# A change to a kernel

A Trainium2 kernel in raw Bass. Each change is traced through the code before it is run; then its result is given, and at the end why.

## The inputs

The reference program's inputs, by name, type and shape:

~~~text
x: float32 [100000, 32]
src: int32 [50000]
dst: int32 [50000]
edge_type_86: int32 [50000]
L0_gnn_W: float32 [32, 32]
L0_gnn_att_src: float32 [32]
L0_gnn_att_dst: float32 [32]
L0_gnn_bias: float32 [32]
L1_gnn_W1_l: float32 [64, 32]
L1_gnn_W1_r: float32 [64, 32]
L1_gnn_b1: float32 [64]
L1_gnn_W2_l: float32 [32, 64]
L1_gnn_W2_r: float32 [32, 64]
L1_gnn_b2: float32 [32]
L2_gnn_W1: float32 [32, 128]
L2_gnn_b1: float32 [128]
L2_gnn_W2: float32 [128, 32]
L2_gnn_b2: float32 [32]
L3_gnn_weight: float32 [16, 32, 32]
L3_gnn_w_comp: float32 [86, 16]
L3_gnn_self_loop_weight: float32 [32, 32]
L3_gnn_A1_w: float32 [32, 32]
L3_gnn_A1_b: float32 [32]
L3_gnn_A2_w: float32 [32, 32]
L3_gnn_A2_b: float32 [32]
L3_gnn_rel_emb: float32 [86, 32]
~~~

## The kernel

This version passes the check below. Parts that the changes do not touch are left out, as marked.

~~~python
import concourse.bass as bass
from concourse import mybir
from contextlib import ExitStack
f32 = mybir.dt.float32
i32 = mybir.dt.int32
ALU = mybir.AluOpType
ACT = mybir.ActivationFunctionType
AX = mybir.AxisListType
P = 128
F = 32
N, E = 100000, 50000
C = 28
Q = C // 4
EC = 14
ET = EC * C
EPAD = P * ET
NC = 28
NT = NC * C
NPAD = P * NT
# ... lines 20 to 25 left out
CW = CON + 1
NREL, NB = 86, 16
RT = 3 * F + NB
EPS = 1e-5
NEG = -1.0e38
def bc_feat(ap, n=F):
    return ap.unsqueeze(2).to_broadcast([ap.shape[0], ap.shape[1], n])
def bc_tile(ap, n):
    return ap.unsqueeze(1).to_broadcast([ap.shape[0], n, ap.shape[1]])
def dve_norm(nc, dve, w, x, out, T, n, done=None, lo=0, hi=F, meanwhile=(None, None)):
    nc.vector.tensor_reduce(w.stat[:, 0, 0:T], x, AX.X, ALU.add)
    dve.drain()
    nc.vector.scalar_tensor_tensor(out=w.xc[:, 0:T, :], in0=bc_feat(w.stat[:, 0, 0:T]), scalar=-1.0 / F,
# ... lines 39 to 42 left out
    nc.vector.tensor_reduce(w.stat[:, 1, 0:T], w.sq[:, 0:T, :], AX.X, ALU.add).then_inc(w.summed, 1)
# ... lines 44 to 46 left out
    nc.vector.reciprocal(w.stat[:, 3, 0:T], w.stat[:, 2, 0:T])
    dve.drain()
    last = nc.vector.scalar_tensor_tensor(out=out, in0=w.xc[:, 0:T, lo:hi], scalar=0.0,
                                          in1=bc_feat(w.stat[:, 3, 0:T], hi - lo), op0=ALU.max, op1=ALU.mult)
    if done is not None:
        last.then_inc(done, 1)
    else:
        dve.drain()
def act_norm(nc, act, w, T, n):
    act_square(nc, act, w, T, n)
    act_root(nc, act, w, T, n)
def act_square(nc, act, w, T, n):
    act.wait_ge(w.centered, n + (w.base + 1))
    nc.scalar.activation(w.sq[:, 0:T, :], w.xc[:, 0:T, :], ACT.Square).then_inc(w.squared, 1)
def act_root(nc, act, w, T, n):
    act.wait_ge(w.summed, n + (w.base + 1))
    nc.scalar.activation(w.stat[:, 2, 0:T], w.stat[:, 1, 0:T], ACT.Sqrt, bias=w.eps[:, 0:1],
                         scale=1.0 / F).then_inc(w.rooted, 1)
def pool_wait(g, pool, *waits):
    for sem, value in waits:
        pool.wait_ge(sem, value)
    pool.sem_inc(g.pool_steps, 1)
class Norm:
    def __init__(self, nc, ctx, g, stage, T, norms):
        self.xc = ctx.enter_context(nc.sbuf_tensor(f"{stage}_xc", [P, T, F], f32))
        self.sq = ctx.enter_context(nc.sbuf_tensor(f"{stage}_sq", [P, T, F], f32))
        self.stat = ctx.enter_context(nc.sbuf_tensor(f"{stage}_stat", [P, 4, T], f32))
        self.eps = g.eps
        self.centered, self.squared, self.summed, self.rooted = g.norm_sems
# ... lines 76 to 79 left out
def pe_quads(nc, pt, src, ident, nquads, done):
    for q in range(nquads):
        last = nc.tensor.transpose(pt[:, q * P:(q + 1) * P], src[:, 4 * q:4 * q + 4, :].rearrange("p t f -> p (t f)"),
                                   ident)
    last.then_inc(done, 1)
def stage_setup(nc, g):
    with ExitStack() as ctx:
        sb = lambda name, shape, dt=f32: ctx.enter_context(nc.sbuf_tensor(name, shape, dt))
        dwin = sb("dst_windows", [P, 3, ET], i32)
        dwf = sb("dst_windows_f", [P, 3, ET])
        endf = sb("end_index_f", [P, ET])
        endi = sb("end_index", [P, ET], i32)
        att4 = sb("att_cols", [F, 3])
        wT = sb("W_T", [F, F])
        pw = ctx.enter_context(nc.psum_tensor("p_watt", [P, 512], f32))
        pa = ctx.enter_context(nc.psum_tensor("p_all", [P, 512], f32))
# ... lines 96 to 100 left out
        def _(sp):
            for k in range(3):
                sp.dma_start(dwin[:, k, :], g.dst_flat[k:k + EPAD].rearrange("(p t) -> p t", t=ET)).then_inc(dst_loaded, 16)
# ... lines 104 to 108 left out
            def load(dst, src):
                nonlocal n
                n += 1
                sp.dma_start(dst, src).then_inc(loaded, 16)
            for j in range(4):
                load(g.w0[F * j:F * (j + 1), F * j:F * (j + 1)], g.W)
                r, jj = j // 2, j % 2
                load(g.w1l[F * j:F * (j + 1), r, HID1 * jj:HID1 * (jj + 1)], g.W1_lT)
                load(g.w1r[F * j:F * (j + 1), r, HID1 * jj:HID1 * (jj + 1)], g.W1_rT)
            for jj in range(2):
                k = HID1 * jj
                load(g.w1gr[k:k + HID1, k:k + F], g.W2_lT)
                load(g.w1gr[k:k + HID1, k + F:k + 2 * F], g.W2_rT)
                load(g.b1col[k:k + HID1, 0:1], g.L1_b1.unsqueeze(1))
            load(g.bias0[:], g.bias.partition_broadcast(P))
            load(g.b1out[:], g.L1_b2.partition_broadcast(P))
# ... lines 125 to 129 left out
        def _(pool):
            nc.gpsimd.memset(g.ident[:], 0.0)
            nc.gpsimd.memset(g.before[:], 1.0)
            pool.drain()
            nc.gpsimd.affine_select(out=g.ident[:], in_=g.ident[:], compare_op=ALU.not_equal, fill=1.0, base=0,
# ... lines 135 to 142 left out
        def _(dve):
            dve.sem_inc(g.scatter_sems[3], 2)
# ... lines 145 to 153 left out
            nc.vector.tensor_tensor(g.same[:], dwf[:, 1, :], dwf[:, 0, :], ALU.is_equal)
            nc.vector.tensor_tensor(g.more[:], dwf[:, 1, :], dwf[:, 2, :], ALU.is_equal)
            dve.drain()
            nc.vector.tensor_scalar(g.end[:], g.more[:], -1.0, 1.0, ALU.mult, ALU.add)
            nc.vector.tensor_tensor_scan(g.pre[:], g.same[:], g.same[:], 1.0, ALU.mult, ALU.mult)
            nc.vector.tensor_tensor_scan(g.suf[:, ::-1], g.more[:, ::-1], g.more[:, ::-1], 1.0, ALU.mult, ALU.mult)
            nc.vector.tensor_scalar(endf[:], g.more[:], float(OUTSIDE), None, ALU.mult)
# ... lines 161 to 174 left out
        def _(pe):
            pe.wait_ge(att_sum, 1)
            for k in range(3):
                last = nc.tensor.matmul(pw[:, k * F:(k + 1) * F], att4[:, k:k + 1].to_broadcast([F, P]), wT[:], start=True, stop=True)
            last.then_inc(watt_done, 1)
            pe.wait_ge(flags, 2)
            pe.wait_ge(ident_set, 1)
            nc.tensor.matmul(pa[0:CARRY, 0:P], g.pre[:, ET - 1:ET].to_broadcast([P, CARRY]), g.ident[:], start=True, stop=True)
            nc.tensor.matmul(pa[0:CARRY, P:2 * P], g.suf[:, 0:1].to_broadcast([P, CARRY]), g.ident[:], start=True,
                             stop=True).then_inc(all_done, 1)
    stage_carry(nc, g, "deg", [g.deg[:, ET - 1:ET]])
# ... lines 186 to 193 left out
def stage_carry(nc, g, stage, parts, reverse=False, greatest=False):
    n = sum(p.shape[1] for p in parts)
    with ExitStack() as ctx:
# ... lines 197 to 199 left out
        pr = ctx.enter_context(nc.psum_tensor(f"{stage}_prow", [n, P], f32))
        pc = ctx.enter_context(nc.psum_tensor(f"{stage}_pcol", [P, n], f32))
# ... lines 202 to 226 left out
        def _(pe):
            pe.wait_ge(copied, now)
            nc.tensor.transpose(pr[:], own[:], g.ident[:]).then_inc(turned, 1)
            pe.wait_ge(scanned, now)
            nc.tensor.transpose(pc[:], row[:, 1:P + 1] if reverse else row[:, 0:P], g.ident[0:n, 0:n]).then_inc(back, 1)
def stage_first_gather(nc, g):
    st = "s1"
    with ExitStack() as ctx:
        sb = lambda name, shape, dt=f32: ctx.enter_context(nc.sbuf_tensor(f"{st}_{name}", shape, dt))
        pb = lambda name: ctx.enter_context(nc.psum_tensor(f"{st}_{name}", [P, 1024], f32))
        S = lambda name: g.sem(f"{st}_{name}")
        w = Norm(nc, ctx, g, st, C, 12 * PAIRS)
        ring = sb("ring", [P, 2, 2, C, F])
        idx = sb("idx", [P, 2, 2, C], i32)
# ... lines 241 to 250 left out
        idx_here = [S("idx_here0"), S("idx_here1")]
        rows = [S("rows0"), S("rows1")]
        x0_here = [S("x0_here0"), S("x0_here1")]
        ring_free, h_edge_ready = S("ring_free"), S("h_edge_ready")
        h0_ready, h1_ready, turned, turned_sb = S("h0_ready"), S("h1_ready"), S("turned"), S("turned_sb")
        w_done, hid_done, hid_sb, gr_done = S("w_done"), S("hid_done"), S("hid_sb"), S("gr_done")
        x1_ready, x2_ready, stored, dense_free = S("x1_ready"), S("x2_ready"), S("stored"), S("dense_free")
# ... lines 258 to 261 left out
        def cols(t, k, n=C * F):
            return t.rearrange("(p t) f -> p (t f)", p=P)[:, bass.ds(k * (C * F), n)]
        @block.sync
        def _(sp):
            def load_idx(c, a):
                sp.dma_start(idx[:, a, 0, :], g.src[:, bass.ds(c * C, C)]).then_inc(idx_here[a], 16)
                sp.dma_start(idx[:, a, 1, :], g.dst[:, bass.ds(c * C, C)]).then_inc(idx_here[a], 16)
            def load_x(k, b):
                sp.dma_start(x0[:, b].rearrange("p t f -> p (t f)"), cols(g.x, k)).then_inc(x0_here[b], 16)
            sp.sem_inc(dense_free, 2)
# ... lines 272 to 274 left out
            def turn(i, more):
                for a in range(2):
                    for m in range(2):
# ... lines 278 to 280 left out
                        if more or a == 0:
# ... lines 282 to 286 left out
                        sp.sem_inc(dense_free, 1)
                    if more:
# ... lines 289 to 305 left out
        def _(dve):
# ... lines 307 to 331 left out
            def edge_dots(c):
# ... lines 333 to 340 left out
                nc.vector.scalar_tensor_tensor(out=g.e_edge[:, bass.ds(c * C, C)], in0=dots[:, 3, :], scalar=0.2,
                                               in1=dots[:, 3, :], op0=ALU.mult, op1=ALU.max)
                nc.vector.scalar_tensor_tensor(out=g.e_self[:, bass.ds(c * C, C)], in0=dots[:, 2, :], scalar=0.2,
# ... lines 344 to 352 left out
            def step(i, a, more):
# ... lines 354 to 359 left out
                if more:
                    node_a(0, c + 2, n0 + 4)
                edge_norm(i, a, 1, n0 + (5 if more else 4))
# ... lines 363 to 372 left out
        def _(act):
            act.sem_inc(ring_free, 2)
# ... lines 375 to 381 left out
            def keep_edges(c, a):
                act.wait_ge(h_edge_ready, c + 1)
                nc.scalar.copy(g.agg[:, bass.ds(c * C, C), :], hedge[:, 0:C, :])
                nc.scalar.copy(g.xd[:, bass.ds(c * C, C), :], ring[:, a, 1])
# ... lines 386 to 398 left out
            def step(i, a, more):
# ... lines 400 to 408 left out
                if more:
                    act_norm(nc, act, w, C, n0 + 4)
                hidden(k + 1)
                act_norm(nc, act, w, C, n0 + (5 if more else 4))
                if more:
# ... lines 414 to 423 left out
        def _(pe):
            def project(k):
                pe.wait_ge(h0_ready, k + 1)
                pe_quads(nc, pT, hd[:, 0], g.ident[:], Q, turned)
                pe.wait_ge(turned_sb, k * 2 + 1)
                for q in range(Q):
                    last = nc.tensor.matmul(pW[:, q * P:(q + 1) * P], tsb[:, q * P:(q + 1) * P], g.w0[:], start=True, stop=True)
                last.then_inc(w_done, 1)
            def second_layer(k):
                pe.wait_ge(h1_ready, k + 1)
                pe_quads(nc, pT, hd[:, 1], g.ident[:], Q, turned)
                pe.wait_ge(turned_sb, k * 2 + 2)
                for half in range(2):
                    if half:
                        pe.wait_ge(hid_sb, k * 2 + 1)
                    for s in range(Q):
                        r = half * Q + s
                        last = nc.tensor.matmul(pH[:, s * P:(s + 1) * P], g.w1r[:, r % 2, :],
                                                tsb[:, (r // 2) * P:(r // 2 + 1) * P], start=True, stop=True)
                    last.then_inc(hid_done, 1)
                for half in range(2):
                    pe.wait_ge(hid_sb, k * 2 + (half + 1))
                    for s in range(Q):
                        last = nc.tensor.matmul((pG, pH)[half][:, s * P:(s + 1) * P], hid[:, half, s * P:(s + 1) * P], g.w1gr[:],
                                                start=True, stop=True)
                    last.then_inc(gr_done, 1)
# ... lines 450 to 454 left out
def stage_softmax(nc, g):
    with ExitStack() as ctx:
        sb = lambda name: ctx.enter_context(nc.sbuf_tensor(f"sm_{name}", [P, ET], f32))
# ... lines 458 to 467 left out
        stage_carry(nc, g, "sm_max", [most[:, ET - 1:ET]], greatest=True)
        with ExitStack() as inner:
            block = inner.enter_context(nc.Block())
            @block.vector
            def _(dve):
# ... lines 473 to 477 left out
                nc.vector.tensor_tensor_scan(top[:, ::-1], g.more[:, ::-1], most[:, ::-1], 0.0, ALU.mult, ALU.add)
        stage_carry(nc, g, "sm_back", [top[:, 0:1]], reverse=True)
        less, raised = g.sem("sm_less"), g.sem("sm_raised")
        with ExitStack() as inner:
            block = inner.enter_context(nc.Block())
            @block.vector
            def _(dve):
# ... lines 485 to 491 left out
                nc.vector.tensor_tensor(g.agg[:], g.agg[:], bc_feat(g.e_edge[:]), ALU.mult)
# ... lines 493 to 500 left out
        stage_carry(nc, g, "sm_sum", [g.agg[:, ET - 1, :], g.rden[:, ET - 1:ET]])
# ... lines 502 to 513 left out
class Scatter:
    def __init__(self, nc, ctx, g, stage, width=F):
        self.rows = ctx.enter_context(nc.sbuf_tensor(f"{stage}_out_rows", [P, 2, C, width], f32))
        self.idx = ctx.enter_context(nc.sbuf_tensor(f"{stage}_out_idx", [P, 2, C], i32))
# ... lines 518 to 529 left out
def sp_scatter(g, sp, s):
    def load(c, a):
        sp.dma_start(s.idx[:, a, :], g.end_index[:, bass.ds(c * C, C)]).then_inc(s.idx_here[a], 16)
    load(0, 0)
    load(1, 1)
    with sp.Fori(0, PAIRS - 1) as i:
        for a in range(2):
            s.wait_done(sp, i, a)
            sp.sem_inc(s.free, 1)
            load(i * 2 + (a + 2), a)
    for a in range(2):
        s.wait_done(sp, PAIRS - 1, a)
        sp.sem_inc(s.free, 1)
# ... lines 543 to 553 left out
def dve_true_sum(nc, dve, g, tmp, c, lo=0, hi=F):
    part = bass.ds(c * C, C)
    nc.vector.tensor_tensor(tmp, bc_tile(g.carry[:, lo:hi], C), bc_feat(g.pre[:, part], hi - lo), ALU.mult)
# ... lines 557 to 559 left out
def stage_scatter_x1(nc, g):
    st = "s2"
    with ExitStack() as ctx:
# ... lines 563 to 566 left out
        tsb = ctx.enter_context(nc.sbuf_tensor("s2_z_T", [P, Q * P], f32))
        pT = ctx.enter_context(nc.psum_tensor("s2_pT", [P, 1024], f32))
        pW = ctx.enter_context(nc.psum_tensor("s2_pW", [P, 1024], f32))
# ... lines 570 to 578 left out
        def _(dve):
            with dve.Fori(0, PAIRS) as i:
                for a in range(2):
                    c = i * 2 + a
                    part = bass.ds(c * C, C)
                    dve_norm(nc, dve, w, g.xd[:, part, :], hd[:], C, c)
                    nc.vector.tensor_tensor(hd[:], hd[:], bc_feat(g.e_self[:, part]), ALU.mult)
                    dve_true_sum(nc, dve, g, z[:], c)
                    nc.vector.tensor_tensor(z[:], z[:], bc_feat(g.rden[:, part]), ALU.mult)
# ... lines 588 to 596 left out
        def _(act):
            with act.Fori(0, PAIRS) as i:
                for a in range(2):
# ... lines 600 to 604 left out
                    nc.scalar.copy(g.xd[:, bass.ds(c * C, C), :], s.rows[:, a])
        @block.tensor
        def _(pe):
            with pe.Fori(0, PAIRS) as i:
                for a in range(2):
                    c = i * 2 + a
                    pe.wait_ge(z_ready, c + 1)
                    pe_quads(nc, pT, z, g.ident[:], Q, turned)
                    pe.wait_ge(turned_sb, c + 1)
                    for q in range(Q):
                        o = pW[:, q * P:(q + 1) * P]
                        last = nc.tensor.matmul(o, tsb[:, q * P:(q + 1) * P], g.w0[:], start=True, stop=True)
                    last.then_inc(w_done, 1)
def stage_gather(nc, g, st, table, norm, lo=0, hi=F, beside=None, radial=None):
    K = hi - lo
    NORMS = 3 if radial is not None else 1
    with ExitStack() as ctx:
        w = Norm(nc, ctx, g, st, C, NORMS * EC) if norm else None
        sb = lambda name, shape, dt=f32: ctx.enter_context(nc.sbuf_tensor(f"{st}_{name}", shape, dt))
        ring = sb("ring", [P, 2, C, F])
        idx = sb("idx", [P, 2, C], i32)
# ... lines 626 to 635 left out
        def _(sp):
            def load(c, a):
                sp.dma_start(idx[:, a, :], g.src[:, bass.ds(c * C, C)]).then_inc(idx_here[a], 16)
            def load_nodes(k, m):
                sp.dma_start(node[:, m].rearrange("p t f -> p (t f)"),
                             table.rearrange("(p t) f -> p (t f)", p=P)[:, bass.ds(k * (C * F), C * F)]).then_inc(nodes_here[m], 16)
# ... lines 642 to 645 left out
            load(0, 0)
            load(1, 1)
# ... lines 648 to 652 left out
            with sp.Fori(0, PAIRS - 1) as i:
                for a in range(2):
                    sp.wait_ge(rows[a], i * ONCE + ONCE)
                    load(i * 2 + (a + 2), a)
# ... lines 657 to 673 left out
        def _(dve):
            dve.sem_inc(ring_free, 2)
# ... lines 676 to 679 left out
            with dve.Fori(0, PAIRS) as i:
                for a in range(2):
                    c = i * 2 + a
                    part = bass.ds(c * C, C)
                    if radial is not None:
                        for m in range(2):
                            dve.wait_ge(nodes_here[m], c * 16 + 16)
                            dve_norm(nc, dve, w, node[:, m], radial[:, bass.ds(c * (2 * C) + m * C, C), :], C,
# ... lines 688 to 701 left out
        def _(act):
            act.sem_inc(run_free, 2)
            with act.Fori(0, PAIRS) as i:
                for a in range(2):
# ... lines 706 to 709 left out
                    nc.scalar.copy(g.agg[:, bass.ds(c * C, C), 0:K], run[:, a]).then_inc(run_free, 1)
# ... lines 711 to 731 left out
class LateWeights:
    def __init__(self, nc, ctx, third_ctx, g):
        self.nc, self.g, self.n = nc, g, 0
        sb = lambda name, shape: ctx.enter_context(nc.sbuf_tensor(name, shape, f32))
# ... lines 736 to 740 left out
    def dve(self, dve):
# ... lines 742 to 745 left out
        for f in range(CON):
            nc.vector.tensor_tensor_scan(g.con[:, ::-1, f], g.more[:, ::-1], g.con[:, ::-1, f], 0.0, ALU.mult, ALU.add)
# ... lines 748 to 750 left out
    def load(self, sp, dst, src):
        sp.dma_start(dst, src).then_inc(self.loaded, 16)
        self.n += 16
    def sp(self, sp):
# ... lines 755 to 757 left out
        sp.dma_start(g.relrow[:, 0:F], g.A1_b.partition_broadcast(NREL)).then_inc(self.rel_loaded, 16)
        sp.dma_start(self.a2b[:], g.A2_b.partition_broadcast(NREL)).then_inc(self.rel_loaded, 16)
        self.load(sp, g.w2out[:], g.L2_W2)
        self.load(sp, g.b2col[:], g.L2_b1.unsqueeze(1))
        sp.wait_ge(self.padded, 1)
        for j in range(4):
            rows = slice(F * j, F * (j + 1))
            self.load(sp, g.b2out[rows, :], g.L2_b2.unsqueeze(1))
            self.load(sp, g.w2in[rows, j, :], g.L2_W1)
            self.load(sp, g.w3[rows, j, :], g.weight)
            self.load(sp, g.w3x[rows, j, 0:F], g.slw)
            self.load(sp, g.w3x[rows, j, F:2 * F], g.A1_wT)
            self.load(sp, g.w3y[rows, j, 0:F], g.A2_wT)
    def sp_end(self, sp):
        sp.wait_ge(self.loaded, self.n)
def stage_scatter_g(nc, g):
    st = "s4"
    with ExitStack() as ctx:
        sb = lambda name, shape: ctx.enter_context(nc.sbuf_tensor(f"{st}_{name}", shape, f32))
        pb = lambda name: ctx.enter_context(nc.psum_tensor(f"{st}_{name}", [P, 1024], f32))
        S = lambda name: g.sem(f"{st}_{name}")
# ... lines 779 to 781 left out
        tsb, hid = sb("T", [P, 2, Q * P]), sb("hid_T", [P, 2, Q * P])
        pT, pU, pH, pG = pb("pT"), pb("pU"), pb("pH"), pb("pG")
        ready, turned, turned_sb, hid_done, hid_sb, gr_done = (
            S(x) for x in ("ready", "turned", "turned_sb", "hid_done", "hid_sb", "gr_done"))
# ... lines 786 to 793 left out
        def _(dve):
            def front(c):
                dve_true_sum(nc, dve, g, tmp[:], c)
                dve.wait_ge(turned, c * 2 + 2)
                nc.vector.tensor_tensor(mean[:], tmp[:], bc_feat(g.rdeg[:, bass.ds(c * C, C)]), ALU.mult).then_inc(ready, 1)
                dve_norm(nc, dve, w, g.xd[:, bass.ds(c * C, C), :], hd[:], C, c, ready)
            def back(c, a):
                nc.vector.tensor_tensor(g.xd[:, bass.ds(c * C, C), :], g.xd[:, bass.ds(c * C, C), :],
# ... lines 802 to 804 left out
                for half in range(2):
                    H = C // 2
                    part = bass.ds(c * C + half * H, H)
# ... lines 808 to 812 left out
            dve.sem_inc(turned, 2)
# ... lines 814 to 839 left out
        def _(pe):
            with pe.Fori(0, EC) as c:
                pe.wait_ge(ready, c * 2 + 1)
                pe_quads(nc, pT, mean, g.ident[:], Q, turned)
                pe.wait_ge(ready, c * 2 + 2)
                pe_quads(nc, pU, hd, g.ident[:], Q, turned)
                pe.wait_ge(turned_sb, c * 2 + 2)
                s.wait_ready(pe, c - 1)
                for half in range(2):
                    if half:
                        pe.wait_ge(hid_sb, c * 2 + 1)
                    for k in range(Q):
# ... lines 852 to 855 left out
                        last = nc.tensor.matmul(o, g.w1r[:, r % 2, :], tsb[:, 1, q], start=False, stop=True)
                    last.then_inc(hid_done, 1)
                for half in range(2):
                    pe.wait_ge(hid_sb, c * 2 + (half + 1))
                    for k in range(Q):
                        last = nc.tensor.matmul((pG, pH)[half][:, k * P:(k + 1) * P], hid[:, half, k * P:(k + 1) * P],
                                                g.w1gr[:], start=True, stop=True)
                    last.then_inc(gr_done, 1)
def stage_scatter_x2(nc, g):
    st = "s6"
    with ExitStack() as ctx:
        w = Norm(nc, ctx, g, st, C, EC)
        s = Scatter(nc, ctx, g, st)
        tmp = ctx.enter_context(nc.sbuf_tensor("s6_mean", [P, C, F], f32))
        block = ctx.enter_context(nc.Block())
        @block.sync
        def _(sp):
            sp_scatter(g, sp, s)
        @block.gpsimd
        def _(pool):
            pool_scatter(nc, g, pool, s, g.X2)
        @block.vector
        def _(dve):
            with dve.Fori(0, PAIRS) as i:
                for a in range(2):
                    c = i * 2 + a
                    part = bass.ds(c * C, C)
                    dve_true_sum(nc, dve, g, tmp[:], c)
                    nc.vector.tensor_tensor(tmp[:], tmp[:], bc_feat(g.rdeg[:, part]), ALU.mult)
                    dve.drain()
                    s.wait_free(dve, c)
                    nc.vector.tensor_tensor(s.rows[:, a], g.xd[:, part, :], tmp[:], ALU.add)
                    dve.drain().then_inc(s.ready, 1)
                    dve_norm(nc, dve, w, s.rows[:, a], tmp[:, :, CON:F], C, c, lo=CON, hi=F)
                    nc.vector.tensor_tensor(g.con[:, part, :], tmp[:, :, CON:F], bc_feat(g.end[:, part], CON), ALU.mult)
                    dve.drain()
        @block.scalar
        def _(act):
            with act.Fori(0, PAIRS) as i:
                for a in range(2):
                    act_norm(nc, act, w, C, i * 2 + a)
def stage_symmetric(nc, g):
    st = "s8"
    with ExitStack() as ctx:
# ... lines 900 to 907 stand in the diff
        add = sb("add_rows", [P, 2, C, CW])
# ... lines 909 to 917 stand in the diff
        tables = (g.sum_a, g.sum_b)
        PER = 16 * C
        LAG = 2
        @block.sync
        def _(sp):
# ... lines 923 to 948 stand in the diff
        @block.gpsimd
        def _(pool):
            nc.gpsimd.iota(trash_i[:], pattern=[[0, 1]], base=NPAD, channel_multiplier=1)
            pool.drain()
            nc.gpsimd.tensor_copy(trash[:], trash_i[:])
            pool.drain().then_inc(trash_set, 1)
            with pool.Fori(0, PAIRS) as i:
                for a in range(2):
                    c = i * 2 + a
                    s.wait_idx(pool, i, a)
                    s.wait_ready(pool, c)
                    pool_wait(g, pool)
                    for n in range(C + LAG):
                        if n < C:
                            pool.indirect_dma_start(
                                out=g.sum_dst, out_offset=bass.IndirectOffsetOnAxis(ap=s.idx[:, a, n:n + 1], axis=0),
                                in_=s.rows[:, a, n, :], in_offset=None, bounds_check=NPAD - 1, oob_is_err=False,
                            ).then_inc(s.done[a], 16)
                        t = n - LAG
                        if t < 0:
                            continue
                        if t == 0:
                            pool_wait(g, pool, (idx_ready, c + 1), (add_ready, c + 1))
                        b, turn = t % 2, (a * C + t) // 2
                        if turn:
                            pool_wait(g, pool, (added[b], i * PER + 16 * turn))
                        elif b == 0:
                            pool_wait(g, pool, (add_free, i * 2 + 2))
                        pool.indirect_dma_start(
                            out=tables[b], out_offset=bass.IndirectOffsetOnAxis(ap=aidx[:, a, t:t + 1], axis=0),
                            in_=add[:, a, t, :], in_offset=None, bounds_check=NTRASH - 1, oob_is_err=True,
                            compute_op=ALU.add,
# ... lines 981 to 987 stand in the diff
            with dve.Fori(0, PAIRS) as i:
# ... lines 989 to 994 stand in the diff
                    dve.drain().then_inc(s.ready, 1)
                    nc.vector.tensor_tensor(val[:, :, 0:CON], bc_tile(g.carry_back[:, 0:CON], C),
# ... lines 997 to 1008 stand in the diff
                    dve.drain()
                    nc.vector.tensor_scalar(srcf[:], srcf[:], trash[:, 0:1], None, ALU.subtract)
                    dve.drain()
                    nc.vector.scalar_tensor_tensor(out=srcf[:], in0=rank[:], scalar=0.0, in1=srcf[:], op0=ALU.is_equal,
# ... lines 1013 to 1025 stand in the diff
                    for t in range(C):
                        last = nc.tensor.matmul(pS[:, t * CW:(t + 1) * CW], eq[:, t, :], val[:, t, :], start=True, stop=True)
                    last.then_inc(summed, 1)
                pe.wait_ge(add_ready, i * 2 + 2)
        @block.scalar
        def _(act):
            with act.Fori(0, PAIRS) as i:
                for a in range(2):
                    c = i * 2 + a
                    act.wait_ge(summed, c + 1)
                    act.wait_ge(add_free, c + 1)
                    nc.scalar.copy(add[:, a].rearrange("p t w -> p (t w)"), pS[:, 0:C * CW]).then_inc(add_ready, 1)
def stage_third_layer(nc, g):
    st = "s9"
    with ExitStack() as ctx:
        sb = lambda name, shape: ctx.enter_context(nc.sbuf_tensor(f"{st}_{name}", shape, f32))
        S = lambda name: g.sem(f"{st}_{name}")
        W = C * F
        x2 = sb("x2", [P, 4, C, F])
        x3 = sb("x3", [P, 2, C, F])
        sums = sb("sums", [P, 2, 3, C, CW])
        deg = sb("deg", [P, C])
        comb = sb("combined", [P, C, F])
        tsb = sb("T", [P, 2, W])
        hid = sb("hid_T", [P, 8, 512])
        osb = sb("out_T", [P, W])
        pb = lambda name, n=1: ctx.enter_context(nc.psum_tensor(f"{st}_{name}", [P, 512 * n], f32))
        pH, pO = [pb(f"pH{n}") for n in range(4)], pb("pO", 2)
        PARTS = ((0, 512), (512, W - 512))
        here = [S("here0"), S("here1")]
        turned, hid_done, hid_sb, out_done, out_sb, out_used, x3_ready, x3_free, stored = (
            S(x) for x in ("turned", "hid_done", "hid_sb", "out_done", "out_sb", "out_used", "x3_ready", "x3_free", "stored"))
        block = ctx.enter_context(nc.Block())
        TURNS = NC // 4
        assert NC % 4 == 0
        def cols(t, k, width):
            return t[0:NPAD, :].rearrange("(p t) f -> p (t f)", p=P)[:, bass.ds(k * (C * width), C * width)]
        @block.sync
        def _(sp):
            def load(k, m):
                b = m % 2
                sp.dma_start(x2[:, m].rearrange("p t f -> p (t f)"), cols(g.X2, k, F)).then_inc(here[b], 16)
                for j, table in enumerate((g.sum_dst, g.sum_a, g.sum_b)):
                    sp.dma_start(sums[:, b, j].rearrange("p t f -> p (t f)"), cols(table, k, CW)).then_inc(here[b], 16)
            def step(k, m, ahead):
                sp.wait_ge(x3_ready, k + 1)
                if ahead:
                    load(k + 4, m)
                sp.dma_start(cols(g.out, k, F), x3[:, m % 2].rearrange("p t f -> p (t f)")).then_inc(stored, 16)
                sp.wait_ge(stored, k * 16 + 16)
                sp.sem_inc(x3_free, 1)
            sp.sem_inc(x3_free, 2)
            load(0, 0)
            load(1, 1)
            for m in (2, 3):
                sp.wait_ge(turned, m - 1)
                load(m, m)
# ... lines 1083 to 1088 left out
        def _(dve):
            def first(k, m, pair, start=False):
                b = m % 2
                dve.wait_ge(here[b], pair * 64 + 64)
# ... lines 1093 to 1098 left out
                nc.vector.tensor_copy(comb[:, :, 0:CON], g.radial[:, bass.ds(k * C, C), :])
                dve.drain()
                nc.vector.tensor_tensor(comb[:, :, CON:F], sums[:, b, 0, :, 0:CON], bc_feat(deg[:], CON), ALU.mult)
# ... lines 1102 to 1146 left out
        def _(pe):
# ... lines 1148 to 1156 left out
            def out(k, part):
                c0, width = PARTS[part]
                pe.wait_ge(hid_sb, k * 8 + (part * 4 + 4))
                for j in range(4):
                    last = nc.tensor.matmul(pO[F * j:F * (j + 1), c0:c0 + width], g.w2out[:], hid[:, part * 4 + j, 0:width],
                                            start=True, stop=True)
                return last
            def step(k, b, start=False, more=True):
# ... lines 1165 to 1169 left out
                if more:
# ... lines 1171 to 1177 left out
            step(NC - 1, 1, more=False)
def stage_relations(nc, g):
    st = "s10"
    with ExitStack() as ctx:
        sb = lambda name, shape, dt=f32: ctx.enter_context(nc.sbuf_tensor(f"{st}_{name}", shape, dt))
        pb = lambda name, n=1: ctx.enter_context(nc.psum_tensor(f"{st}_{name}", [P, 512 * n], f32))
        S = lambda name: g.sem(f"{st}_{name}")
        w = Norm(nc, ctx, g, st, C, 2 * EC)
        ring = sb("ring", [P, 2, 2, C, F])
        idx = sb("idx", [P, 2, 2, C], i32)
        h = (sb("h", [P, C, F]), w.xc)
        etype = sb("etype", [NREL, C * P], i32)
# ... lines 1190 to 1199 left out
        idx_here, rows = [S("idx_here0"), S("idx_here1")], [S("rows0"), S("rows1")]
        (ring_free, type_here, h_ready, hot_ready, turned, turned_sb, rel_done, rel_sb, bases_done, bases_used,
         scored, squashed, run_ready, run_free) = (S(x) for x in (
# ... lines 1203 to 1208 left out
        def _(sp):
            def load_idx(c, a):
                sp.dma_start(idx[:, a, 0, :], g.src[:, bass.ds(c * C, C)]).then_inc(idx_here[a], 16)
                sp.dma_start(idx[:, a, 1, :], g.dst[:, bass.ds(c * C, C)]).then_inc(idx_here[a], 16)
            def load_type(c, first=False):
                if not first:
                    sp.wait_ge(rel_done, c * Q)
                sp.dma_start(etype[:], g.etype_rows[bass.ds(c * (C * P), C * P)].partition_broadcast(NREL)).then_inc(type_here, 16)
# ... lines 1217 to 1237 left out
        def _(dve):
# ... lines 1239 to 1242 left out
            def one_hot(c):
                dve.wait_ge(type_here, c * 16 + 16)
                nc.vector.tensor_scalar(onehot, etype[:], g.relid[:, 0:1], None, ALU.is_equal).then_inc(hot_ready, 1)
            def pairs(c, a, ds):
                for d in ds:
# ... lines 1248 to 1251 left out
                    nc.vector.tensor_tensor(bases[:, d % 2], pX[d % 2][:].rearrange("p (t o b) -> p t o b", t=2, b=NB),
                                            rel[:, a, ts, RT - NB:RT].unsqueeze(2).to_broadcast([P, 2, F, NB]), ALU.mult)
                    dve.drain().then_inc(bases_used, 1)
                    nc.vector.tensor_reduce(msg[:, ts, :], bases[:, d % 2], AX.X, ALU.add)
            def messages(c, a, more):
                part = bass.ds(c * C, C)
# ... lines 1258 to 1263 left out
                nc.vector.tensor_tensor(rel[:, a, :, 0:F], rel[:, a, :, 0:F], bc_feat(g.end[:, part]), ALU.mult)
                if more:
                    one_hot(c + 1)
                dve.wait_ge(squashed, c + 1)
                nc.vector.tensor_tensor(msg[:], msg[:], bc_feat(att[:, 1, :]), ALU.mult)
# ... lines 1269 to 1296 left out
        def _(act):
# ... lines 1298 to 1302 left out
            def keep_rows(c, a):
                nc.scalar.copy(g.xd[:, bass.ds(c * C, C), :], ring[:, a, 1])
# ... lines 1305 to 1312 left out
            def keep_sums(c):
                act.wait_ge(run_ready, c + 1)
                nc.scalar.copy(g.agg[:, bass.ds(c * C, C), :], run[:]).then_inc(run_free, 1)
# ... lines 1316 to 1328 left out
            act.sem_inc(run_free, 1)
            act.sem_inc(ring_free, 2)
# ... lines 1331 to 1347 left out
        def _(pe):
            def quads(c):
                for k in range(2):
                    pe.wait_ge(h_ready, c * 2 + (k + 1))
                    pe_quads(nc, pT, h[k], g.ident[:], Q, turned)
                    pe.wait_ge(turned_sb, c * 2 + (k + 1))
            def body(c, start):
                pe.wait_ge(hot_ready, c + 1)
                for q in range(Q):
# ... lines 1357 to 1362 left out
                    for j in range(4):
                        t = 4 * q + j
                        last = nc.tensor.matmul(o[:, j, F:RT], onehot[:, t * P:(t + 1) * P], g.relrow[:], start=False,
                                                stop=(j == 3))
                    last.then_inc(rel_done, 1)
                    for d in (2 * q, 2 * q + 1):
                        if d > 1 or not start:
                            pe.wait_ge(bases_used, c * D + (d - 1))
                        for j in range(2):
                            last = nc.tensor.matmul(pX[d % 2][:, j * 512:(j + 1) * 512], tsb[:, 0, quad],
                                                    g.w3[:, (2 * d + j) % 4, :], start=True, stop=True)
                        last.then_inc(bases_done, 1)
            quads(0)
            body(0, True)
            with pe.Fori(1, EC) as c:
                quads(c)
                body(c, False)
def stage_scatter_out(nc, g):
    with ExitStack() as ctx:
        s = Scatter(nc, ctx, g, "s11")
        tmp = ctx.enter_context(nc.sbuf_tensor("s11_sum", [P, C, F], f32))
        block = ctx.enter_context(nc.Block())
        @block.sync
        def _(sp):
            sp_scatter(g, sp, s)
        @block.gpsimd
        def _(pool):
            pool_scatter(nc, g, pool, s, g.out)
        @block.vector
        def _(dve):
            with dve.Fori(0, PAIRS) as i:
                for a in range(2):
                    c = i * 2 + a
                    dve_true_sum(nc, dve, g, tmp[:], c)
                    s.wait_free(dve, c)
                    nc.vector.scalar_tensor_tensor(out=s.rows[:, a], in0=tmp[:], scalar=0.0, in1=g.xd[:, bass.ds(c * C, C), :],
                                                   op0=ALU.max, op1=ALU.add)
# ... lines 1400 to 1407 stand in the diff
    g.weight, g.w_comp, g.slw, g.A1_wT, g.A1_b, g.A2_wT, g.A2_b, g.rel_emb = (
        A[k] for k in ("weight", "w_comp", "slw", "A1_wT", "A1_b", "A2_wT", "A2_b", "rel_emb"))
    g.out = A["out"]
    dram = lambda name, shape, dt=f32: nc.dram_tensor(name, shape, dt, kind="ExternalOutput" if name in dbg else "Internal").ap()
    g.X1, g.X2, g.G = (dram(n, (NPAD, F)) for n in ("x1_table", "x2_table", "g_table"))
    g.sum_dst, g.sum_a, g.sum_b = (dram(n, (NTRASH, CW)) for n in ("sum_dst_table", "sum_a_table", "sum_b_table"))
    g.end_index = dram("end_index_table", (P, ET), i32)
    with ExitStack() as ctx:
        g.sem = lambda name: ctx.enter_context(nc.semaphore(name))
        sb = lambda name, shape, dt=f32: ctx.enter_context(nc.sbuf_tensor(name, shape, dt))
        g.pool_steps = g.sem("pool_steps")
        g.norm_sems = [g.sem(f"norm_{x}") for x in ("centered", "squared", "summed", "rooted")]
        g.carry_sems = [g.sem(f"carry_{x}") for x in ("copied", "turned", "scanned", "back")]
        g.scatter_sems = ([g.sem(f"scatter_idx_here{a}") for a in range(2)], [g.sem(f"scattered{a}") for a in range(2)],
                          g.sem("scatter_rows_ready"), g.sem("scatter_rows_free"))
        g.norms = g.carries = g.scatters = 0
        g.xd = sb("x_dst", [P, ET, F])
        g.radial = g.xd[:].rearrange("p t f -> p (t f)").rearrange("p (n k) -> p n k", k=CON)
        g.agg = sb("agg", [P, ET, F])
        g.same, g.more, g.end = (sb(n, [P, ET]) for n in ("same_as_before", "same_as_after", "is_last"))
        g.pre, g.suf = sb("same_from_start", [P, ET]), sb("same_to_end", [P, ET])
        g.deg, g.rdeg = sb("deg", [P, ET]), sb("rdeg", [P, ET])
        g.preall, g.sufall = sb("preall", [CARRY, P]), sb("sufall", [CARRY, P])
        g.carry, g.carry_back = sb("carry", [P, CARRY]), sb("carry_back", [P, CARRY])
        g.ident, g.before = sb("ident", [P, P]), sb("before", [P, P])
        g.relid, g.relid_i, g.eps = sb("relid", [NREL, 1]), sb("relid_i", [NREL, 1], i32), sb("eps", [P, 1])
        first_weights = ctx.enter_context(ExitStack())
        sb1 = lambda name, shape: first_weights.enter_context(nc.sbuf_tensor(name, shape, f32))
        g.w0, g.bias0, g.watt = sb1("w0", [P, P]), sb1("bias0", [P, F]), sb1("watt", [P, 3, F])
        g.w1l, g.w1r, g.w1gr = sb1("w1l", [P, 2, P]), sb1("w1r", [P, 2, P]), sb1("w1gr", [P, P])
        g.b1col, g.b1out = sb1("b1col", [P, 1]), sb1("b1out", [P, F])
        stage_setup(nc, g)
        if stages < 1: return
        with ExitStack() as attention:
            g.e_edge, g.e_self = (attention.enter_context(nc.sbuf_tensor(n, [P, ET], f32)) for n in ("e_edge", "e_self"))
            stage_first_gather(nc, g)
            if stages < 2: return
            g.rden = attention.enter_context(nc.sbuf_tensor("rden", [P, ET], f32))
# ... lines 1446 to 1450 left out
        stage_carry(nc, g, "s3c", [g.agg[:, ET - 1, :]])
        stage_scatter_g(nc, g)
        first_weights.close()
        if stages < 4: return
        stage_gather(nc, g, "s5", g.G, norm=False)
        stage_carry(nc, g, "s5c", [g.agg[:, ET - 1, :]])
        late_space = ctx.enter_context(ExitStack())
        third_weights = ctx.enter_context(ExitStack())
        late = LateWeights(nc, late_space, third_weights, g)
        with ExitStack() as con:
            g.con = con.enter_context(nc.sbuf_tensor("conical_dst", [P, ET, CON], f32))
            stage_scatter_x2(nc, g)
            if stages < 5: return
            stage_gather(nc, g, "s7", g.X2, norm=True, lo=CON, hi=F, beside=late, radial=g.radial)
            stage_carry(nc, g, "s7c", [g.agg[:, ET - 1, 0:CON]])
            stage_carry(nc, g, "s7r", [g.con[:, 0, :]], reverse=True)
            stage_symmetric(nc, g)
        if stages < 6: return
        stage_third_layer(nc, g)
        third_weights.close()
        if stages < 7: return
        stage_relations(nc, g)
        stage_carry(nc, g, "s10c", [g.agg[:, ET - 1, :]])
        stage_scatter_out(nc, g)
def kernel(x, src, dst, edge_type_86, L0_gnn_W, L0_gnn_att_src, L0_gnn_att_dst, L0_gnn_bias, L1_gnn_W1_l, L1_gnn_W1_r,
           L1_gnn_b1, L1_gnn_W2_l, L1_gnn_W2_r, L1_gnn_b2, L2_gnn_W1, L2_gnn_b1, L2_gnn_W2, L2_gnn_b2, L3_gnn_weight,
           L3_gnn_w_comp, L3_gnn_self_loop_weight, L3_gnn_A1_w, L3_gnn_A1_b, L3_gnn_A2_w, L3_gnn_A2_b, L3_gnn_rel_emb,
           launch=None):
    import numpy as np
    def rows(a, fill):
        a = np.asarray(a)
        out = np.full((EPAD,), fill, a.dtype)
        out[:E] = a
        return out
    src_p, dst_p, et_p = rows(src, N), rows(dst, N), rows(edge_type_86, 0)
    xp = np.zeros((NPAD, F), np.float32)
    xp[:N] = np.asarray(x)
    flat = np.full((EPAD + 2,), -1, np.int32)
    flat[1:-1] = dst_p
# ... lines 1490 to 1496 stand in the diff
        "L2_b2": L2_gnn_b2, "weight": np.transpose(np.asarray(L3_gnn_weight), (1, 2, 0)).reshape(F, NB * F), "w_comp": L3_gnn_w_comp, "slw": L3_gnn_self_loop_weight,
        "A1_wT": T(L3_gnn_A1_w), "A1_b": L3_gnn_A1_b, "A2_wT": T(L3_gnn_A2_w), "A2_b": L3_gnn_A2_b,
        "rel_emb": L3_gnn_rel_emb,
    }
    arrays = {k: np.ascontiguousarray(np.asarray(a)) for k, a in arrays.items()}
    import concourse.bacc as bacc
    from concourse.bass_utils import run_bass_kernel_spmd
    nc = bacc.Bacc("TRN2", target_bir_lowering=False, num_devices=1)
    A = {k: nc.dram_tensor(f"in_{k}", a.shape, mybir.dt.from_np(a.dtype), kind="ExternalInput").ap() for k, a in arrays.items()}
    A["out"] = nc.dram_tensor("out_x", (NPAD, F), f32, kind="ExternalOutput").ap()
    if launch is not None:
        return launch(nc, A, arrays)
    build(nc, A)
    r = run_bass_kernel_spmd(nc, [{f"in_{k}": a for k, a in arrays.items()}], core_ids=[0])
    return r.results[0]["out_x"][:N]
~~~

## The check

Each version is built for the chip and then run in the instruction-level simulator with its race detector on. The run must end, and the outputs must be finite and agree with the reference within bounds. A version can fail by a data race, a semaphore race, a deadlock, NaN or inf, wrong values, a read of memory that it has not written, or a refusal by the build. The simulator fills memory that was never written with NaN and refuses most reads of bytes that still belong to an earlier tile.

## Change 1, to the kernel above

~~~diff
--- before.py
+++ after.py
@@ -900,8 +900,7 @@
         sb = lambda name, shape, dt=f32: ctx.enter_context(nc.sbuf_tensor(f"{st}_{name}", shape, dt))
         S = lambda name: g.sem(f"{st}_{name}")
         s = Scatter(nc, ctx, g, st, CW)
-        srcb = sb("src_rows", [P, C, P], i32)
-        srcc = sb("src_cols", [P, 2, C], i32)
+        srcc = sb("src", [P, 2, C], i32)
         eq = sb("equal", [P, C, P])
         eqb = sb("equal_before", [P, C, P])
         val = sb("values", [P, C, CW])
@@ -909,9 +908,11 @@
         aidx = sb("add_idx", [P, 2, C], i32)
         rank, srcf = sb("rank", [P, C]), sb("src_f", [P, C])
         trash, trash_i = sb("trash", [P, 1]), sb("trash_i", [P, 1], i32)
+        pB = ctx.enter_context(nc.psum_tensor("s8_pB", [P, C * P], f32))
         pS = ctx.enter_context(nc.psum_tensor("s8_pS", [P, 512], f32))
-        here, used, eq_ready, summed, add_ready, trash_set = (
-            S(x) for x in ("src_here", "src_used", "eq_ready", "summed", "add_ready", "trash_set"))
+        here = [S("src_here0"), S("src_here1")]
+        src_ready, spread, eq_ready, summed, add_ready, trash_set = (
+            S(x) for x in ("src_ready", "src_spread", "eq_ready", "summed", "add_ready", "trash_set"))
         idx_ready, add_free = S("add_idx_ready"), S("add_free")
         added = [S("added_a"), S("added_b")]
         block = ctx.enter_context(nc.Block())
@@ -923,26 +924,22 @@
             def load(c, a):
                 sp.dma_start(s.idx[:, a, :], g.end_index[:, bass.ds(c * C, C)]).then_inc(s.idx_here[a], 16)
             def load_src(c, a):
-                sp.wait_ge(used, c + 1)
-                sp.dma_start(srcb[:].rearrange("p t k -> p (t k)"),
-                             g.src_rows[bass.ds(c * (C * P), C * P)].partition_broadcast(P)).then_inc(here, 16)
-                sp.dma_start(srcc[:, a, :], g.src[:, bass.ds(c * C, C)]).then_inc(here, 16)
+                sp.dma_start(srcc[:, a, :], g.src[:, bass.ds(c * C, C)]).then_inc(here[a], 16)
             sp.sem_inc(add_free, 2)
-            load(0, 0)
-            load(1, 1)
-            load_src(0, 0)
+            for a in range(2):
+                load_src(a, a)
+                load(a, a)
             def turn(i, more):
-                load_src(i * 2 + 1, 1)
                 for a in range(2):
                     s.wait_done(sp, i, a)
                     sp.sem_inc(s.free, 1)
                     if more:
                         load(i * 2 + (a + 2), a)
+                        sp.wait_ge(src_ready, i * 2 + (a + 1))
+                        load_src(i * 2 + (a + 2), a)
                     for b in range(2):
                         sp.wait_ge(added[b], i * PER + (a + 1) * (PER // 2))
                     sp.sem_inc(add_free, 1)
-                    if more and a == 0:
-                        load_src(i * 2 + 2, 0)
             with sp.Fori(0, PAIRS - 1) as i:
                 turn(i, True)
             turn(PAIRS - 1, False)
@@ -981,7 +978,6 @@
                         ).then_inc(added[b], 16)
         @block.vector
         def _(dve):
-            dve.sem_inc(used, 1)
             nc.vector.memset(val[:], 1.0)
             dve.drain()
             dve.wait_ge(trash_set, 1)
@@ -989,6 +985,9 @@
                 for a in range(2):
                     c = i * 2 + a
                     part = bass.ds(c * C, C)
+                    dve.wait_ge(here[a], i * 16 + 16)
+                    nc.vector.tensor_copy(srcf[:], srcc[:, a, :])
+                    dve.drain().then_inc(src_ready, 1)
                     s.wait_free(dve, c)
                     dve_true_sum(nc, dve, g, s.rows[:, a, :, 0:CON], c, 0, CON)
                     nc.vector.tensor_copy(s.rows[:, a, :, CON:CW], g.deg[:, part].unsqueeze(2))
@@ -997,12 +996,9 @@
                                             bc_feat(g.suf[:, part], CON), ALU.mult)
                     dve.drain()
                     nc.vector.tensor_tensor(val[:, :, 0:CON], val[:, :, 0:CON], g.con[:, part, :], ALU.add)
-                    dve.wait_ge(here, c * 32 + 32)
-                    nc.vector.tensor_copy(srcf[:], srcc[:, a, :])
-                    dve.drain()
-                    nc.vector.tensor_tensor(eq[:], srcb[:], bc_feat(srcf[:], P), ALU.is_equal)
+                    dve.wait_ge(spread, c + 1)
+                    nc.vector.tensor_tensor(eq[:], pB[:].rearrange("p (t k) -> p t k", k=P), bc_feat(srcf[:], P), ALU.is_equal)
                     dve.drain().then_inc(eq_ready, 1)
-                    dve.drain().then_inc(used, 1)
                     nc.vector.tensor_tensor(eqb[:], eq[:], bc_tile(g.before[:], C), ALU.mult)
                     dve.drain()
                     nc.vector.tensor_reduce(rank[:], eqb[:], AX.X, ALU.add)
@@ -1013,13 +1009,18 @@
                                                    op1=ALU.mult)
                     dve.drain()
                     dve.wait_ge(add_free, c + 1)
-                    nc.vector.tensor_scalar(aidx[:, a, :], srcf[:], trash[:, 0:1], None, ALU.add).then_inc(idx_ready, 1)
+                    nc.vector.tensor_scalar(aidx[:, a, :], srcf[:], trash[:, 0:1], None, ALU.add)
+                    dve.drain().then_inc(idx_ready, 1)
                     dve.wait_ge(summed, c + 1)
         @block.tensor
         def _(pe):
             with pe.Fori(0, PAIRS) as i:
                 for a in range(2):
                     c = i * 2 + a
+                    pe.wait_ge(src_ready, c + 1)
+                    for t in range(C):
+                        last = nc.tensor.transpose(pB[:, t * P:(t + 1) * P], srcf[:, t:t + 1].to_broadcast([P, P]), g.ident[:])
+                    last.then_inc(spread, 1)
                     pe.wait_ge(eq_ready, c + 1)
                     if a:
                         pe.wait_ge(add_ready, c)
@@ -1400,8 +1401,8 @@
                     dve.drain().then_inc(s.ready, 1)
 def build(nc, A, stages=99, dbg=()):
     g = Globals()
-    g.x, g.src, g.dst, g.dst_flat, g.src_rows, g.etype_rows = (
-        A[k] for k in ("x", "src", "dst", "dst_flat", "src_rows", "etype_rows"))
+    g.x, g.src, g.dst, g.dst_flat, g.etype_rows = (
+        A[k] for k in ("x", "src", "dst", "dst_flat", "etype_rows"))
     g.W, g.WT, g.att_src, g.att_dst, g.bias = (A[k] for k in ("W", "WT", "att_src", "att_dst", "bias"))
     g.W1_lT, g.W1_rT, g.L1_b1, g.W2_lT, g.W2_rT, g.L1_b2 = (A[k] for k in ("W1_lT", "W1_rT", "L1_b1", "W2_lT", "W2_rT", "L1_b2"))
     g.L2_W1, g.L2_b1, g.L2_W2, g.L2_b2 = (A[k] for k in ("L2_W1", "L2_b1", "L2_W2", "L2_b2"))
@@ -1490,7 +1491,7 @@
     T = lambda a: np.ascontiguousarray(np.asarray(a).T)
     arrays = {
         "x": xp, "src": src_p.reshape(P, ET), "dst": dst_p.reshape(P, ET), "dst_flat": flat,
-        "src_rows": T(src_p.reshape(P, ET)).reshape(-1), "etype_rows": T(et_p.reshape(P, ET)).reshape(-1),
+        "etype_rows": T(et_p.reshape(P, ET)).reshape(-1),
         "W": L0_gnn_W, "WT": T(L0_gnn_W), "att_src": L0_gnn_att_src, "att_dst": L0_gnn_att_dst, "bias": L0_gnn_bias,
         "W1_lT": T(L1_gnn_W1_l), "W1_rT": T(L1_gnn_W1_r), "L1_b1": L1_gnn_b1, "W2_lT": T(L1_gnn_W2_l),
         "W2_rT": T(L1_gnn_W2_r), "L1_b2": L1_gnn_b2, "L2_W1": L2_gnn_W1, "L2_b1": L2_gnn_b1, "L2_W2": L2_gnn_W2,
~~~

### Trace

1. The diff in order.
 - Allocations: `srcb` [P, C, P] i32 goes. `srcc` is renamed. PSUM `pB` [P, 3584] f32 is new beside `pS`. `here` becomes two semaphores, `used` goes, and `src_ready` and `spread` come.
 - SP: `load_src` loads only `srcc[:, a, :]` on `here[a]`. Both slots are loaded first, and chunk c+2 is loaded in `turn` behind `src_ready`.
 - DVE: the `used` increments go. `srcf` is filled at the head of the chunk with a drain raising `src_ready`. `eq` now reads `pB` after `spread`. The `aidx` write gets a drain that carries `idx_ready`.
 - PE: 28 transposes of broadcast `srcf` columns into `pB`, then `spread`.
 - Host and build: the `src_rows` input is dropped.

2. PSUM space. `pB` takes 28·128·4 = 14336 bytes = 7·2048, and `pS` takes 2048. The sum is 16384 bytes, exactly the 16 KiB of a partition. Transpose t writes bytes 512t to 512t+511, four to a bank: t=3 ends at 2047, t=4 starts at 2048, t=27 ends at 14335. No output crosses a bank. `stage_carry` allocates its PSUM inside its own `ExitStack`, as do the other stages with printed PSUM allocations, so their banks are free here. `LateWeights` shows only an SBUF helper; its lines 736 to 740 are left out.

3. SBUF shrinks by 14336 bytes per partition for `srcb`, and nothing of size replaces it. No sum is needed. The semaphores grow by two net; not every name is printed.

4. Is the spread the same matrix as before? The old `srcb[p, t, k]` was `src_rows[c*C*P + t*P + k]`, which the host builds as T(src), so it equals src[k, c*C + t]. The new call transposes `srcf[:, t:t+1].to_broadcast([P, P])`: in[k, m] = srcf[k, t], so out[m, k] = srcf[k, t]. Viewed by `rearrange("p (t k) -> p t k", k=P)`, `pB[p, t, k]` = src[k, c*C+t]. The two agree. The values reach 100000, below 2^24, so the i32 to f32 copy and the f32 pass through the PE keep them whole, and `is_equal` is exact. All 128 partitions and all 3584 columns are written before the read.

5. Operand rules. The transpose reads f32 SBUF with a zero-step free axis; dim 0 still steps one partition. The setup stage feeds such a broadcast to the PE through `g.pre[:, ET - 1:ET].to_broadcast([P, CARRY])`. Input, identity and output are all f32, with 128 columns. `eq` has one PSUM input (`pB`) and one SBUF input (`bc_feat(srcf[:], P)`), within the single-PSUM-input limit of the PSUM page of the Trainium skill. That read spans seven banks; the advanced-details page of the Trainium skill says one instruction may read several. Shapes are [P, 28, 128] on both inputs and the output.

6. `srcc` and `here[a]`. Chunk 0: SP issues `load_src(0, 0)`, `here[0]` reaches 16, and DVE waits for 0·16+16 = 16. Chunk 1: `here[1]` 16. In `turn(0)`, a=0, SP waits `src_ready` ≥ 1 before loading chunk 2 into slot 0. That increment rides on the drain after the copy out of `srcc[:, 0, :]`, so the slot is consumed. DVE then waits `here[0]` ≥ 32 at i=1. Middle, i=6, a=1, c=13: SP waits 14 and loads chunk 15; DVE later waits 7·16+16 = 128, the eighth load on `here[1]`. Last load: i=12, a=1, chunk 27, giving 14·16 = 224, matching 13·16+16. Could two loads on one semaphore be in flight together? Chunk c+2 is issued only after DVE passed the wait for c, so no partial counts mix.

7. `srcf` between DVE and PE. DVE copies, drains, raises `src_ready` to c+1; PE waits c+1 and reads. DVE next modifies `srcf` in the subtraction of `trash`, after `spread` ≥ c+1 has passed. `last.then_inc(spread, 1)` sits on the last transpose, and the TensorE page of the Trainium skill says matmuls complete in program order, so all 28 reads are over. The head copy of chunk c+1 overwrites a `srcf` that `aidx` reads at the end of chunk c; the new `dve.drain().then_inc(idx_ready, 1)` closes that, and `summed` follows as well.

8. `pB` reuse. May the transposes of chunk 1 overwrite `pB` while DVE computes `eq` of chunk 0? PE waits `src_ready` ≥ 2. DVE raises it after the head copy of chunk 1, which stands behind the drain that raised `eq_ready` to 1, hence behind the `pB` read. The order holds, also across the loop's back edge (c=1 to c=2, value 3).

9. Bank conflicts. ACT reads `pS` under `add_ready` while PE may already transpose the next chunk. `pS` occupies the eighth bank and `pB` the other seven, so PE and ACT meet in no bank. PE's writes to `pS` wait `add_ready` ≥ c when a=1, and the wait for `i * 2 + 2` at the end of the body guards the even chunks.

10. Removed waits. `used` protected `srcb`, which is gone. The drain between the `val` addition and the comparison is gone too; PE reads `val` only after `eq_ready`, whose drain follows both instructions. `eqb` reads `eq` after that same drain. `eq` and `val` of chunk c are held by `dve.wait_ge(summed, c + 1)` until the matmuls end. Nothing lost its guard.

11. Deadlock. PE chunk 0 needs `src_ready` 1, which DVE gives before any wait on PE. DVE waits `spread` 1, then gives `eq_ready` 1; PE gives `summed` 1. Chunk 1: DVE passes `summed` 1 and raises `src_ready` 2, and PE goes on. For chunk 2, DVE needs `here[0]` 32, so SP must pass `wait_done(0, 0)`, which rests on Pool's scatters of chunk 0. Those need chunk 0's `s.ready`; the adds need `idx_ready` 1 and `add_ready` 1, all given by chunk 0. DVE's `add_free` ≥ 3 for chunk 2 comes from SP after the `added` waits of chunk 0. In `turn(i)`, a=1, SP waits `src_ready` ≥ 2i+2, available once DVE leaves chunk 2i, which needs `add_free` ≥ 2i+1; SP has already given 2+2i+1. No cycle. The last turn has `more=False` and adds no wait.

12. Names. `src_rows` leaves both the `arrays` dictionary and the `A[k]` tuple, and its one printed reader is deleted. The i32 `srcc` is written by DMA before its only printed reader. `g.ident` is written in setup.

13. Weighing. No step leaves a fault. The riskiest new access is the seven-bank `pB`, rewritten by PE each chunk while DVE compares from it; the `src_ready` wait behind the `eq_ready` drain closes it. The remaining doubt lies in the exact PSUM fit and in unseen lines. The forecast is a pass.

Verdict before the run: it passes the check (chance of passing: 87 in 100).

### Result

The version passed the check.

## Why change 1 passed

A near version failed with a data race:

~~~text
RaceCondition: Single-core race (core 0)
WRITE(s8_src_f) without proper synchronization with prior op READ(s8_src_f) which is DVE instruction #2774, but this WRITE is only synchronized with DVE instructions through #2773.
Prior Instruction I-5541 : DVE TensorScalarPtr wait:S[s8_add_free]>=R[DVE_tmp_5527] out=[dt.int32@s8_add_idx_set:[[56, 128], [1, 28]]] in=[dt.float32@s8_src_f_set:[[28, 128], [1, 28]], dt.float32@s8_trash_set:[[1, 128], [1, 1]]] op0=AluOpType.add reverse0=False op1=AluOpType.bypass reverse1=False apply_transpose=False is_tensor_scalar_addr=False is_scalar_tensor_tensor=False is_tensor_tensor_scan=False negate_second_output=False  update:S[s8_add_idx_ready]++1
[cut]
~~~

From that version to this one:

~~~diff
--- before.py
+++ after.py
@@ -1010,5 +1010,6 @@
                     dve.drain()
                     dve.wait_ge(add_free, c + 1)
-                    nc.vector.tensor_scalar(aidx[:, a, :], srcf[:], trash[:, 0:1], None, ALU.add).then_inc(idx_ready, 1)
+                    nc.vector.tensor_scalar(aidx[:, a, :], srcf[:], trash[:, 0:1], None, ALU.add)
+                    dve.drain().then_inc(idx_ready, 1)
                     dve.wait_ge(summed, c + 1)
         @block.tensor
@@ -1401,6 +1402,6 @@
 def build(nc, A, stages=99, dbg=()):
     g = Globals()
-    g.x, g.src, g.dst, g.dst_flat, g.src_rows, g.etype_rows = (
-        A[k] for k in ("x", "src", "dst", "dst_flat", "src_rows", "etype_rows"))
+    g.x, g.src, g.dst, g.dst_flat, g.etype_rows = (
+        A[k] for k in ("x", "src", "dst", "dst_flat", "etype_rows"))
     g.W, g.WT, g.att_src, g.att_dst, g.bias = (A[k] for k in ("W", "WT", "att_src", "att_dst", "bias"))
     g.W1_lT, g.W1_rT, g.L1_b1, g.W2_lT, g.W2_rT, g.L1_b2 = (A[k] for k in ("W1_lT", "W1_rT", "L1_b1", "W2_lT", "W2_rT", "L1_b2"))
@@ -1491,5 +1492,5 @@
     arrays = {
         "x": xp, "src": src_p.reshape(P, ET), "dst": dst_p.reshape(P, ET), "dst_flat": flat,
-        "src_rows": T(src_p.reshape(P, ET)).reshape(-1), "etype_rows": T(et_p.reshape(P, ET)).reshape(-1),
+        "etype_rows": T(et_p.reshape(P, ET)).reshape(-1),
         "W": L0_gnn_W, "WT": T(L0_gnn_W), "att_src": L0_gnn_att_src, "att_dst": L0_gnn_att_dst, "bias": L0_gnn_bias,
         "W1_lT": T(L1_gnn_W1_l), "W1_rT": T(L1_gnn_W1_r), "L1_b1": L1_gnn_b1, "W2_lT": T(L1_gnn_W2_l),
~~~

The place most easily broken is `srcf`. The change moves its refill, `nc.vector.tensor_copy(srcf[:], srcc[:, a, :])`, to the head of the chunk. The last reader in the previous chunk is the `tensor_scalar` that writes `aidx[:, a, :]` from `srcf` and `trash`. After it DVE waits on `summed`, which PE raises from matmuls on `eq` and `val`; that says nothing about the `aidx` instruction.

In the near version that instruction carried `.then_inc(idx_ready, 1)` itself, and no drain stood between it and the refill. The message names it as the prior READ, I-5541, DVE instruction #2774, with the `s8_add_idx_ready` update. The WRITE to `s8_src_f` was ordered only through #2773. The message does not print the writing instruction; it is likely the head copy.

The passing version puts `dve.drain().then_inc(idx_ready, 1)` after the read, so the refill is ordered behind it. In the kernel before the change, the refill came late in the chunk, behind `dve.drain()` lines such as the one after the first `val` product.

The deciding rule comes from the message: DVE program order alone does not order a write after an earlier DVE read of the same bytes. The seven-bank `pB` is held by the `eq_ready` drain before the next `src_ready`.

The trace in hindsight. The forecast was right. Step 7 decided it: it names the `srcf` overwrite against the `aidx` read and the drain that closes it. Its addition "and `summed` follows as well" gives no protection, since `summed` does not cover that read. Step 13 called `pB` "the riskiest new access"; the near version's run shows `srcf` was the tighter place.

Step 3 is right that "The semaphores grow by two net". Six names plus two and two become two plus six plus two and two, 10 to 12, so two is right, and the step stands. Step 6 is false in its middle and last cases. `ET = EC * C` with `EC = 14` gives 14 chunks, 0 to 13, so the loops over two chunks a trip run 7 trips. Chunks 15 and 27 and the trip i=12 do not exist; the last load is chunk 13, issued at i=5, a=1, and brings `here[1]` to 7·16 = 112, matching 6·16+16. The protocol it argues for still holds.

Step 11 rests partly on left-out `Scatter` lines for `wait_done`, and step 2 on left-out lines for PSUM. The result settles the exact 16384-byte PSUM fit and the absence of deadlock in the simulator; chip behaviour was not run.

To carry over. When a buffer's refill moves to the head of a loop body, look for a drain or semaphore between the last same-engine read in the previous trip and that refill; a wait on another engine's unrelated work does not order it.
